# A change to a kernel

A Trainium2 kernel in raw Bass. Each change is traced through the code before it is run; then its result is given, and at the end why.

## The inputs

From the reference program:

~~~python
kernel_name = 'mk_prb_d1_jaxref_r4_0970cb'
_drawn_inputs = setup_inputs
def setup_inputs(seed: int=0):
    np.random.seed(seed)
    _w = jnp.asarray
    def _L0_attn_setup():
        import jax, jax.numpy as jnp
        import numpy as np
        B, L, D = (2, 512, 256)
        H, HD = (16, 64)
        LD = 64
        key = jax.random.key(seed)
        ks = jax.random.split(key, 6)
        s = lambda fan_in: 1.0 / np.sqrt(fan_in)
        x_bld = jax.random.normal(ks[0], (B, L, D), dtype=jnp.float32)
        Wq = jax.random.normal(ks[1], (D, H, HD), dtype=jnp.float32) * s(D)
        Wkv_down = jax.random.normal(ks[2], (D, LD), dtype=jnp.float32) * s(D)
        Wk_up = jax.random.normal(ks[3], (LD, H, HD), dtype=jnp.float32) * s(LD)
        Wv_up = jax.random.normal(ks[4], (LD, H, HD), dtype=jnp.float32) * s(LD)
        Wout = jax.random.normal(ks[5], (H, HD, D), dtype=jnp.float32) * s(H * HD)
        return {'x_bld': x_bld, 'Wq': Wq, 'Wkv_down': Wkv_down, 'Wk_up': Wk_up, 'Wv_up': Wv_up, 'Wout': Wout}
    _L0_attn_in = _L0_attn_setup()
    def _L0_ffn_setup():
        import jax, jax.numpy as jnp
        import numpy as np
        D_MODEL = 256
        key = jax.random.key(seed)
        k_x, k_w, k_a1, k_a2 = jax.random.split(key, 4)
        x = jax.random.normal(k_x, (4, 512, D_MODEL), dtype=jnp.float32)
        weight = jax.random.normal(k_w, (D_MODEL, D_MODEL), dtype=jnp.float32) * 0.02
        aux_weight1 = jax.random.normal(k_a1, (D_MODEL, D_MODEL), dtype=jnp.float32) * 0.02
        aux_weight2 = jax.random.normal(k_a2, (D_MODEL, D_MODEL), dtype=jnp.float32) * 0.02
        bias = jnp.zeros((D_MODEL,), dtype=jnp.float32)
        return {'x': x, 'weight': weight, 'aux_weight1': aux_weight1, 'aux_weight2': aux_weight2, 'bias': bias}
    _L0_ffn_in = _L0_ffn_setup()
    _d = {'L0_attn_x_bld': _L0_attn_in['x_bld'], 'L0_attn_Wq': _L0_attn_in['Wq'], 'L0_attn_Wkv_down': _L0_attn_in['Wkv_down'], 'L0_attn_Wk_up': _L0_attn_in['Wk_up'], 'L0_attn_Wv_up': _L0_attn_in['Wv_up'], 'L0_attn_Wout': _L0_attn_in['Wout'], 'L0_ffn_weight': _L0_ffn_in['weight'], 'L0_ffn_aux_weight1': _L0_ffn_in['aux_weight1'], 'L0_ffn_aux_weight2': _L0_ffn_in['aux_weight2'], 'L0_ffn_bias': _L0_ffn_in['bias']}
    _x0 = _d['L0_attn_x_bld']
    _d['L0_attn_x_bld'] = jax.random.normal(jax.random.fold_in(jax.random.key(seed), 1), (8, 1024, 256), dtype=_x0.dtype)
    del _x0
    return _d
def setup_inputs(seed=0):
    import zlib
    import numpy as np
    out = dict(_drawn_inputs(seed))
    spreads = {'L0_ffn_bias': (0.0, 0.1)}
    factors = {}
    for name, (base, spread) in spreads.items():
        noise = np.random.default_rng([zlib.crc32(name.encode()), seed]).standard_normal(out[name].shape)
        drawn = base * np.exp(spread * noise) if base else spread * noise
        out[name] = jnp.asarray(drawn.astype(out[name].dtype))
    for name, factor in factors.items():
        out[name] = (out[name] * factor).astype(out[name].dtype)
    return out
~~~

## The kernel

This version passes the check below. Parts that the changes do not touch are left out, as marked.

~~~python
from contextlib import ExitStack
import concourse.bass as bass
from concourse import mybir
ALU = mybir.AluOpType
ACT = mybir.ActivationFunctionType
AX = mybir.AxisListType
F32 = mybir.dt.float32
F32R = mybir.dt.float32r
P = 128
BANK = 512
LATENT = 64
HEADS, HD = 16, 64
OCTET = 8
OCTETS = HEADS // OCTET
PAIRS = OCTET // 2
MAX_BANKS = 3
LOWEST = -3.0e38
# ... lines 18 to 20 left out
BLOCKS = 8
SEGMENTS = 2 * OCTETS
UNITS = 4 * SEGMENTS
STEPS = OCTETS * BLOCKS * (BLOCKS + 1) // 2
SEG_STEPS = STEPS // SEGMENTS
AHEAD = 2
LAG = 2
ST_BANKS, PT_SLOTS, Y_SLOTS, SUM_SLOTS = 2, 4, 3, 3
# ... lines 29 to 31 left out
    return 0 if block in SEGMENT_BLOCKS[0] else 1
# ... lines 33 to 39 left out
def max_chunks(unit):
    keys = (block_of(unit) + 1) * P
    cuts = [(0, min(keys, BANK))] + ([(BANK, keys - BANK)] if keys > BANK else [])
    return [(unit, h, k0, w) for h in range(OCTET) for k0, w in cuts]
# ... lines 44 to 46 left out
def body_plan(batches):
# ... lines 48 to 51 left out
    for b in range(batches):
# ... lines 53 to 62 left out
        at = b * STEPS + 2 * SEG_STEPS
# ... lines 64 to 74 left out
    for u in range(batches * UNITS):
        last = first_step(u) + block_of(u)
# ... lines 77 to 83 left out
    for t, slot in enumerate(slots):
# ... lines 85 to 95 left out
        others = [item for item in due[t] if item[0] not in ("MT", "R", "F", "O")]
        st = [[("ST", (t, *step_of[t], g))] if t < n_steps else [] for g in range(2)]
        pv = [("PV", (t - LAG, *step_of[t - LAG]))] if LAG <= t < n_steps + LAG else []
        work = first[t] + st[0] + p1[0] + st[1] + others + p1[1] + pv + sum(p1[2:], [])
        n_chunks = len(chunks)
        on_pe = [k for k, item in enumerate(work) if item[0] not in OFF_PE]
        for k, item in enumerate(work):
            slot.append(item)
            if k in on_pe:
                done = on_pe.index(k) + 1
                while len(chunks) > (len(on_pe) - done) * n_chunks / len(on_pe):
                    slot.append(chunks.pop(0))
# ... lines 108 to 124 stand in the diff
    def __init__(self, plan):
        self.at = {}
        n = {}
        for kind, key in plan:
            group = "P0" if kind in P0_ITEMS else "P1" if kind in P1_ITEMS else kind
            for name in {group, kind}:
                self.at[name, kind, key] = n.get(name, 0)
                n[name] = n.get(name, 0) + 1
    def has(self, kind, key):
        return (kind, kind, key) in self.at
    def of(self, kind, key):
        return self.at[kind, kind, key]
    def p0(self, kind, key):
        return self.at["P0", kind, key]
    def p1(self, kind, key):
        return self.at["P1", kind, key]
def build(nc, x, Wq, Wkv_down, Wk_up, Wv_up, Wout, weight, aux1, aux2, bias, out):
    B, L, D = x.shape
    C = D // P
    IN_BODY = 2
# ... lines 145 to 147 left out
    with ctx:
        def sb(name, shape, dt=F32):
            return ctx.enter_context(nc.sbuf_tensor(name, shape, dt))
        names = []
        def sem(name):
            names.append(ctx.enter_context(nc.semaphore(name)))
            return names[-1]
# ... lines 155 to 157 left out
        k_ones = [sb(f"k_ones{i}", [LATENT + 1, L], F32R) for i in range(2)]
# ... lines 159 to 161 left out
        x_in = sb("x_in", [P, BLOCKS, D])
        xn = sb("xn", [P, BLOCKS, D])
        acc = sb("acc", [P, BLOCKS, D])
        xT_hi = sb("xT_hi", [P, C, L], F32R)
        xT_lo = sb("xT_lo", [P, C, L], F32R)
        y = sb("y", [P, Y_SLOTS, BANK])
        norm = sb("norm", [P, Y_SLOTS, BANK])
        wqk_hi = sb("wqk_hi", [P, C, HEADS * LATENT], F32R)
        wqk_lo = sb("wqk_lo", [P, C, HEADS * LATENT], F32R)
        wvo = sb("wvo", [P, HEADS // 2, D])
        wff_hi = sb("wff_hi", [P, C, D], F32R)
        wff_lo = sb("wff_lo", [P, C, D], F32R)
        wkv_hi = sb("wkv_hi", [P, C, 2 * LATENT], F32R)
        wkv_lo = sb("wkv_lo", [P, C, 2 * LATENT], F32R)
        bias_all = sb("bias_all", [P, D])
        ident = sb("ident", [P, P])
        ident_f = sb("ident_f", [P, LATENT])
        ident2 = sb("ident2", [P, LATENT], F32R)
        ones = sb("ones", [P, LATENT])
        causal = sb("causal", [P, L])
        maxima = sb("maxima", [P, 4, OCTET])
        maxima0 = sb("maxima0", [P, 4, OCTET])
        neg_rows = sb("neg_rows", [OCTET, 4, P], F32R)
        ff = sb("ff", [P, 4, D])
        stats = sb("stats", [P, BLOCKS, 6])
        mean_var = sb("mean_var", [P, BLOCKS, 2])
        ln = sb("ln", [P, 5, BLOCKS])
# ... lines 189 to 199 stand in the diff
        sqrt_done = sem("sqrt_done")
        xn_ready = sem("xn_ready")
        p0_full = sem("p0_full")
        p0_hi = sem("p0_hi")
        p0_free = sem("p0_free")
        q_twice = [sem(f"q_twice{j}") for j in range(PAIRS)]
        max_full = sem("max_full")
        max_free = sem("max_free")
        max_joined = sem("max_joined")
        row_ready = sem("row_ready")
        row_placed = [sem(f"row_placed{i}") for i in range(4)]
        st_full = sem("st_full")
        exp_done = sem("exp_done")
        pool_done = sem("pool_done")
        pv_done = sem("pv_done")
        y_copied = sem("y_copied")
        p1_full = sem("p1_full")
        p1_free = sem("p1_free")
        recip_done = sem("recip_done")
        y_normal = sem("y_normal")
        tanh_done = sem("tanh_done")
        ff_added = sem("ff_added")
        stored = [sem(f"stored{s}") for s in range(2)]
        wq_in = probs[:, 0:2, :].rearrange("p a n -> p (a n)").rearrange("p (c n) -> p c n", c=C)
        wqT = probs[:, 2:4, :].rearrange("p a n -> p (a n)").rearrange("p (j d) -> p j d", d=D)
        wk_in, wv_in = p_sum[0:LATENT, 0, :], p_sum[0:LATENT, 1, :]
        acc_flat = acc[:, :, :].rearrange("p a n -> p (a n)")
        wkT = acc_flat[:, 0:512].rearrange("p (j n) -> p j n", n=LATENT)
# ... lines 228 to 394 stand in the diff
                for c in chunks:
                    for n, (a, b) in enumerate(((0, 0), (0, 1), (1, 0))):
                        last = nc.tensor.matmul(dst, weights(a, c), moving(b, c),
                                                start=(c == 0 and n == 0),
# ... lines 399 to 410 stand in the diff
                    seg, par = unit // 4 % 2, unit // UNITS % 2
                    blk = slice(kb * P, (kb + 1) * P)
                    if g == 0 and s == 0 and count.has("MT", unit):
                        n = count.of("MT", unit)
                        pe.wait_ge(row_placed[n % 4], 16 * (n // 4 + 1))
# ... lines 416 to 418 left out
                    bank = st_bank[n % ST_BANKS]
                    nc.tensor.matmul(bank, k_hilo[par][:, blk],
# ... lines 421 to 425 left out
                elif kind == "PV":
                    t, unit, s = key
                    par = unit // UNITS % 2
                    for g in range(2):
# ... lines 430 to 435 left out
                        last = nc.tensor.matmul(y_bank[g * LATENT:(g + 1) * LATENT, :],
# ... lines 437 to 461 left out
                elif kind == "R":
# ... lines 463 to 465 left out
                    for g in range(2):
                        part = slice(g * BANK, (g + 1) * BANK)
                        src = (probs[:, last_step % PT_SLOTS, part] if block_of(key) == 0
                               else p_sum[:, key % SUM_SLOTS, part])
                        last = nc.tensor.matmul(p1_bank[g * LATENT:(g + 1) * LATENT, :], ones[:, :],
                                                src, start=True, stop=True)
                    last.then_inc(p1_full, 1)
                    n_p1 += 1
                elif kind in ("O0", "O"):
# ... lines 475 to 477 left out
                    for j in (0, 1) if kind == "O0" else (2, 3):
                        last = nc.tensor.matmul(p1_bank[:, 0:D], norm[:, key % Y_SLOTS, j * P:(j + 1) * P],
# ... lines 480 to 484 left out
                elif kind == "F":
                    p1_ready()
                    tok = slice(key[1] * P, (key[1] + 1) * P)
                    three_passes(p1_bank[:, 0:D], lambda a, c: (xT_hi, xT_lo)[a][:, c, tok],
                                 lambda b, c: (wff_hi, wff_lo)[b][:, c, :]).then_inc(p1_full, 1)
                    n_p1 += 1
                elif kind == "T":
                    p0_ready()
                    b, c, half = key
                    pe.wait_ge(xn_ready, count.of("LN3", b) + 1)
                    for k in range(4):
                        last = nc.tensor.transpose(p0_bank[:, k * P:(k + 1) * P],
                                                   xn[:, 4 * half + k, c * P:(c + 1) * P],
                                                   ident[:, :])
                    last.then_inc(p0_full, 1)
                    n_p0 += 1
# ... lines 501 to 506 stand in the diff
                                        chunks=[0 if kind == "K0" else 1])
                    if kind == "K":
                        last.then_inc(p0_full, 1)
# ... lines 510 to 523 stand in the diff
                    last = three_passes(p0_bank, lambda a, c: (wqk_hi, wqk_lo)[a][:, c, at:at + P],
                                        lambda b, c: x_blocks((xT_hi, xT_lo)[b], c, seg),
                                        chunks=[0 if kind == "Q0" else 1])
                    if kind == "Q":
                        last.then_inc(p0_full, 1)
                        n_p0 += 1
                if kind == "MAX":
                    n_max_of[key[0]] = n_max
        n_max_of = {}
# ... lines 533 to 541 stand in the diff
            for kind, key in plan:
                if kind == "ST":
                    t, unit, s, g = key
                    old = t - PT_SLOTS
                    act.wait_ge(st_full, 2 * t + g + 1)
                    if g == 0 and old >= 0:
# ... lines 548 to 550 left out
                        if diagonal and block_of(old_unit) == 0:
                            act.wait_ge(p1_full, count.p1("R", old_unit) + 1)
# ... lines 553 to 559 left out
                elif kind == "PV" and key[2] == block_of(key[1]):
# ... lines 561 to 564 left out
                    nc.scalar.activation(y[:, unit % Y_SLOTS, :], y_bank, ACT.Copy).then_inc(y_copied, 1)
                elif kind == "MT":
                    act.wait_ge(p1_full, count.p1(kind, key) + 1)
# ... lines 568 to 570 left out
                    nc.scalar.activation(neg_rows[:, n % 4, :], p1_bank[0:OCTET, 0:P], ACT.Copy,
                                         scale=-1.0).then_inc(p1_free, 1)
                elif kind == "R":
                    act.wait_ge(p1_full, count.p1(kind, key) + 1)
                    if key >= Y_SLOTS:
                        act.wait_ge(p1_full, count.p1("O", key - Y_SLOTS) + 1)
                    nc.scalar.activation(norm[:, key % Y_SLOTS, :], p1_bank,
                                         ACT.Copy).then_inc(p1_free, 1)
                elif kind == "FT":
                    n = count.of("F", key)
# ... lines 581 to 591 stand in the diff
                                             ACT.Copy).then_inc(p0_hi, 2)
                    elif kind == "K":
                        par, tok = key[0] % 2, slice(key[1] * HALF, (key[1] + 1) * HALF)
                        nc.scalar.activation(k_hilo[par][:, tok], p0_bank,
                                             ACT.Copy).then_inc(p0_hi, 1)
                        nc.scalar.activation(k_ones[par][0:LATENT, tok], p0_bank[0:LATENT, :],
                                             ACT.Copy).then_inc(p0_hi, 1)
                    elif kind == "KN":
                        nc.scalar.activation(
                            latent[key % 2][:, :, :].rearrange("p b n -> p (b n)"), p0_bank,
                            ACT.Copy).then_inc(p0_hi, 2)
                    elif kind == "Q":
                        seg, j = key
                        segment_left(seg)
                        for g in range(2):
# ... lines 607 to 614 stand in the diff
                nonlocal n_chain
                n_chain += 1
                ins.then_inc(ln_chain, 1)
                dve.wait_ge(ln_chain, n_chain)
            for kind, key in plan:
                if kind == "MAX":
                    unit, h, k0, w = key
                    dve.wait_ge(max_full, n_max + 1)
                    bank = max_bank[n_max % MAX_BANKS][:, 0:w]
                    if h == 0 and k0 == 0 and count.has("MT", unit - 4):
                        dve.wait_ge(p1_full, count.p1("MT", unit - 4) + 1)
                    if k0 + w == (block_of(unit) + 1) * P:
                        nc.vector.tensor_tensor_reduce(
                            bank, bank, causal[:, L - w:L], 1.0, LOWEST, ALU.add,
                            ALU.max, maxima[:, unit % 4, h:h + 1]).then_inc(max_free, 1)
# ... lines 630 to 652 left out
                elif kind == "O":
# ... lines 654 to 657 left out
                    else:
                        dve.wait_ge(p1_free, count.p1("O", key - OCTET) + 1)
                    nc.vector.tensor_tensor(acc[:, i, :], acc[:, i, :], p1_bank[:, 0:D],
                                            ALU.add).then_inc(p1_free, 1)
                elif kind == "F":
                    n = count.of("F", key)
                    dve.wait_ge(p1_full, count.p1(kind, key) + 1)
                    if n >= 2:
                        dve.wait_ge(tanh_done, n - 1)
                    nc.vector.tensor_tensor(ff[:, n % 2, :], bias_all[:, :], p1_bank[:, 0:D],
                                            ALU.add).then_inc(p1_free, 1)
                elif kind == "FA":
                    b, i = key
                    n = count.of("FA", key)
                    dve.wait_ge(tanh_done, n + 1)
                    if b > 0:
# ... lines 674 to 682 stand in the diff
                    for i in range(BLOCKS):
                        last = nc.vector.bn_aggr(mean_var[:, i, :], stats[:, i, :])
                    chained(last)
                    nc.vector.tensor_scalar(ln[:, 0, :], mean_var[:, :, 1], EPS, None,
                                            ALU.add).then_inc(var_ready, 1)
                elif kind == "LN3":
                    dve.wait_ge(sqrt_done, count.of("LN2", key) + 1)
                    chained(nc.vector.reciprocal(ln[:, 2, :], ln[:, 1, :]))
                    chained(nc.vector.tensor_tensor(ln[:, 3, :], ln[:, 2, :], ln[:, 2, :],
                                                    ALU.mult))
                    chained(nc.vector.tensor_tensor(ln[:, 4, :], ln[:, 3, :], ln[:, 0, :],
                                                    ALU.mult))
                    chained(nc.vector.tensor_scalar(ln[:, 3, :], ln[:, 4, :], -0.5, 1.5, ALU.mult,
                                                    ALU.add))
                    chained(nc.vector.tensor_tensor(ln[:, 1, :], ln[:, 2, :], ln[:, 3, :],
                                                    ALU.mult))
                    for i in range(BLOCKS):
                        last = nc.vector.tensor_scalar(xn[:, i, :], x_in[:, i, :],
                                                       mean_var[:, i, 0:1], ln[:, 1, i:i + 1],
# ... lines 702 to 708 stand in the diff
                        nc.vector.tensor_tensor(xT_lo[:, c, tok], p0_bank,
                                                xT_hi[:, c, tok].bitcast(F32),
                                                ALU.subtract).then_inc(p0_free, 1)
                    elif kind == "KL":
                        par, tok = key[0] % 2, slice(key[1] * HALF, (key[1] + 1) * HALF)
                        nc.vector.tensor_tensor(k_hilo[par][LATENT:P, tok], p0_bank[LATENT:P, :],
                                                k_hilo[par][LATENT:P, tok].bitcast(F32),
                                                ALU.subtract).then_inc(p0_free, 1)
                    elif kind == "KN":
                        dve.sem_inc(p0_free, 1)
                    elif kind == "QL":
                        seg, j = key
                        for g in range(2):
                            rows = slice(g * LATENT, (g + 1) * LATENT)
                            last = nc.vector.tensor_tensor(
# ... lines 724 to 726 left out
        def gpsimd_program(pool, plan):
            count = Count(plan)
            for kind, key in plan:
# ... lines 730 to 735 left out
                if s == 0:
                    v = probs[:, slot, part].rearrange("p (h q) -> p h q", q=P)
                    nc.gpsimd.affine_select(
                        out=v, in_=v, pattern=[[0, 4], [1, P]], compare_op=ALU.is_ge, fill=0.0,
                        base=0, channel_multiplier=-1).then_inc(pool_done, 1)
# ... lines 741 to 753 left out
        def sync_program(sp, plan, turn):
            count = Count(plan)
            for kind, key in plan:
# ... lines 757 to 771 left out
                elif kind == "O" and octet_of(key) == 1:
                    i = block_of(key)
                    sp.wait_ge(p1_free, count.p1(kind, key) + 1)
                    sp.dma_start(out_by_turn[turn, key // UNITS, i * P:(i + 1) * P, :],
                                 acc[:, i, :]).then_inc(stored[segment_kind(i)], 16)
                elif kind == "X":
                    sp.wait_ge(ff_added, BLOCKS * key)
                    at = (turn + key // IN_BODY) % (B // IN_BODY) if key >= IN_BODY else turn
                    nxt = x_by_turn[at, key % IN_BODY]
                    sp.dma_start(x_in[:, :, :], nxt.rearrange("(i p) d -> p i d", p=P)
                                 ).then_inc(x_loaded, 16)
            for j in range(PAIRS):
                sp.wait_ge(q_twice[j], 32 * sum(k == "Q" and key[1] == j for k, key in plan))
            turned = sum(k == "MT" for k, _ in plan)
            for i in range(min(4, turned)):
                sp.wait_ge(row_placed[i], 16 * ((turned - i + 3) // 4))
            outputs = sum(k == "O" and octet_of(u) == 1 for k, u in plan)
# ... lines 789 to 816 stand in the diff
    import numpy as np
    import concourse.bacc as bacc
    from concourse.bass_utils import run_bass_kernel_spmd
    nc = bacc.Bacc("TRN2", target_bir_lowering=False, num_devices=1)
    arrays, args = {}, []
    for name in _INS:
        a = np.ascontiguousarray(inputs[name])
        arrays[f"in_{name}"] = a
        args.append(nc.dram_tensor(f"in_{name}", a.shape, F32, kind="ExternalInput").ap())
    shape = arrays["in_L0_attn_x_bld"].shape
# ... lines 827 to 830 left out
~~~

## The check

Each version is built for the chip and then run in the instruction-level simulator with its race detector on. The run must end, and the outputs must be finite and agree with the reference within bounds. A version can fail by a data race, a semaphore race, a deadlock, NaN or inf, wrong values, a read of memory that it has not written, or a refusal by the build. The simulator fills memory that was never written with NaN and refuses most reads of bytes that still belong to an earlier tile.

## Change 1, to the kernel above

~~~diff
--- before.py
+++ after.py
@@ -108,17 +108,18 @@
         slot += chunks
     return [item for slot in slots for item in slot]
 def first_plan():
-    plan = [("LN1", 0), ("LN2", 0), ("LN3", 0)]
+    plan = [("LN1", 0), ("LN2", 0), ("W", "constants"), ("LN3", 0), ("W", "turn wq"),
+            ("T", (0, 0, 0)), ("W", "fold wqk")]
     for k in range(4):
-        plan += [("T", (0, k // 2, k % 2)), ("TL", (0, k // 2, k % 2))]
+        plan += [("T", (0, k // 2, k % 2))] * (k > 0) + [("TL", (0, k // 2, k % 2))]
     for k in range(2):
         plan += two_parts("K", (0, k)) + [("KL", (0, k))]
     plan.append(("KN", 0))
     for j in range(PAIRS):
         plan += two_parts("Q", (0, j)) + [("QL", (0, j))]
-    for u in range(AHEAD):
-        plan += [("MAX", c) for c in max_chunks(u)] + [("MT", u)]
-    return plan
+    maxima = [[("MAX", c) for c in max_chunks(u)] for u in range(AHEAD)]
+    return (plan + [("W", "turn others")] + maxima[0] + [("W", "fold wvo"), ("MT", 0)] + maxima[1]
+            + [("W", "fold wff"), ("MT", 1)])
 P0_ITEMS = ("T", "K", "KN", "Q")
 P1_ITEMS = ("MT", "R", "O", "F")
 class Count:
@@ -189,11 +190,16 @@
         ps = ctx.enter_context(nc.psum_tensor("ps", [P, 8, BANK], F32))
         st_bank = [ps[:, i, :] for i in range(ST_BANKS)]
         max_bank = [ps[:, ST_BANKS + i, :] for i in range(MAX_BANKS)]
-        y_bank, p0_bank, p1_bank = ps[:, 5, :], ps[:, 6, :], ps[:, 7, :]
-        loaded = sem("loaded")
-        dve_did = sem("dve_did")
-        pe_did = sem("pe_did")
-        pool_did = sem("pool_did")
+        y_bank, p1_bank = ps[:, 5, :], ps[:, 7, :]
+        wq_banks = [ps[:, n, :] for n in (2, 3, 4, 7)]
+        wk_bank = ps[:, 5, :]
+        wkv_loaded = sem("wkv_loaded")
+        wqk_loaded = sem("wqk_loaded")
+        others_loaded = sem("others_loaded")
+        consts_made = sem("consts_made")
+        w_full = sem("w_full")
+        w_copied = sem("w_copied")
+        w_split = sem("w_split")
         x_loaded = sem("x_loaded")
         ln_chain = sem("ln_chain")
         var_ready = sem("var_ready")
@@ -228,167 +234,172 @@
         wvT = acc_flat[:, 512:1024].rearrange("p (j n) -> p j n", n=LATENT)
         aux12 = acc_flat[:, 1024:1536].rearrange("p (c n) -> p c n", c=C)
         wT = acc_flat[:, 1536:2048].rearrange("p (c n) -> p c n", c=C)
-        wout_in = xn
+        wout_in = xn[:, :, :]
         w_in = y[:, 0, :].rearrange("p (c n) -> p c n", c=C)
         aux1_in = y[:, 1, :].rearrange("p (c n) -> p c n", c=C)
         aux2_in = y[:, 2, :].rearrange("p (c n) -> p c n", c=C)
         aux1T = norm[:, 0, :].rearrange("p (c n) -> p c n", c=C)
         wkv_in = norm[:, 1, 0:C * LATENT].rearrange("p (c n) -> p c n", c=C)
-        with nc.Block() as block:
-            @block.sync
-            def _(sp):
-                for dst, src in (
-                    (wq_in, Wq.rearrange("(c p) h k -> p c (h k)", p=P)),
-                    (wk_in, Wk_up.rearrange("c h k -> c (h k)")),
-                    (wv_in, Wv_up.rearrange("c h k -> c (h k)")),
-                    (aux1_in, aux1.rearrange("(c p) n -> p c n", p=P)),
-                    (w_in, weight.rearrange("(c p) n -> p c n", p=P)),
-                    (aux2_in, aux2.rearrange("(c p) n -> p c n", p=P)),
-                    (wout_in[:, :, :], Wout.rearrange("(j a) k o -> (a k) j o", a=2)),
-                    (wkv_in, Wkv_down.rearrange("(c p) n -> p c n", p=P)),
-                    (bias_all[:, :], bias.rearrange("(a n) -> a n", a=1).broadcast_to([P, D])),
-                    (x_in[:, :, :], x[0].rearrange("(i p) d -> p i d", p=P)),
-                ):
-                    sp.dma_start(dst, src).then_inc(loaded, 16)
-                sp.wait_ge(loaded, 160)
-            @block.gpsimd
-            def _(pool):
-                nc.gpsimd.memset(ident[:, :], 0.0).then_inc(pool_did, 1)
-                nc.gpsimd.memset(ident_f[:, :], 0.0).then_inc(pool_did, 1)
-                nc.gpsimd.memset(causal[:, :], 0.0).then_inc(pool_did, 1)
-                pool.wait_ge(pool_did, 3)
-                nc.gpsimd.affine_select(
-                    out=ident[:, :], in_=ident[:, :], pattern=[[-1, P]], compare_op=ALU.not_equal,
-                    fill=1.0, base=0, channel_multiplier=1).then_inc(pool_did, 1)
-                nc.gpsimd.affine_select(
-                    out=ident_f[:, :], in_=ident_f[:, :], pattern=[[-1, LATENT]],
-                    compare_op=ALU.not_equal, fill=1.0, base=0, channel_multiplier=1,
-                ).then_inc(pool_did, 1)
-                pool.wait_ge(pool_did, 5)
-                nc.gpsimd.affine_select(
-                    out=ident_f[:, :], in_=ident_f[:, :], pattern=[[-1, LATENT]],
-                    compare_op=ALU.not_equal, fill=1.0, base=-LATENT, channel_multiplier=1,
-                ).then_inc(pool_did, 1)
-                nc.gpsimd.affine_select(
-                    out=causal[:, L - P:L], in_=causal[:, L - P:L], pattern=[[-1, P]],
-                    compare_op=ALU.is_ge, fill=LOWEST, base=0, channel_multiplier=1,
-                ).then_inc(pool_did, 1)
-            @block.tensor
-            def _(pe):
-                pe.wait_ge(loaded, 160)
-                pe.wait_ge(pool_did, 7)
-                for j in range(HEADS // 2):
-                    for c in range(C):
-                        at = (j % 2) * D + c * P
-                        nc.tensor.transpose(ps[:, j // 2, at:at + P], wq_in[:, c, j * P:(j + 1) * P],
-                                            ident[:, :]).then_inc(pe_did, 1)
-                for n, w in ((4, wk_in), (5, wv_in)):
-                    for j in range(HEADS // 2):
-                        nc.tensor.transpose(ps[:, n, j * LATENT:(j + 1) * LATENT],
-                                            w[:, j * P:(j + 1) * P],
-                                            ident[0:LATENT, 0:LATENT]).then_inc(pe_did, 1)
-                for n, w in ((6, aux1_in), (7, w_in)):
-                    for k in range(C):
-                        for c in range(C):
-                            at = k * D + c * P
-                            nc.tensor.transpose(ps[:, n, at:at + P], w[:, c, k * P:(k + 1) * P],
-                                                ident[:, :]).then_inc(pe_did, 1)
-                pe.wait_ge(dve_did, 8)
-                for c in range(C):
-                    for k in range(C):
-                        nc.tensor.matmul(ps[:, 0, c * D:(c + 1) * D], aux1T[:, k, c * P:(c + 1) * P],
-                                         aux2_in[:, k, :], start=(k == 0),
-                                         stop=(k == C - 1)).then_inc(pe_did, 1)
-                for c in range(C):
-                    for h in range(HEADS):
-                        r = (h % 2) * HD
-                        at = (h // 2) * LATENT
-                        nc.tensor.matmul(ps[:, 2 + 2 * c + h % 2, at:at + LATENT],
-                                         wqT[r:r + HD, h // 2, c * P:(c + 1) * P],
-                                         wkT[r:r + HD, h // 2, :], start=True,
-                                         stop=True).then_inc(pe_did, 1)
-                for h in range(OCTET):
-                    r = (h % 2) * HD
-                    at = (h // 2 % 2) * D
-                    nc.tensor.matmul(ps[r:r + LATENT, 6 + h // 4, at:at + D],
-                                     wvT[r:r + HD, h // 2, :], wout_in[r:r + HD, h // 2, :],
-                                     start=True, stop=True).then_inc(pe_did, 1)
-                pe.wait_ge(dve_did, 8 + 1 + 8 + 2)
-                for c in range(C):
-                    for k in range(C):
-                        nc.tensor.matmul(ps[:, 1, c * D:(c + 1) * D], wT[:, k, c * P:(c + 1) * P],
-                                         aux12[:, k, :], start=(k == 0),
-                                         stop=(k == C - 1)).then_inc(pe_did, 1)
-                for h in range(OCTET, HEADS):
-                    r = (h % 2) * HD
-                    at = (h // 2 % 2) * D
-                    nc.tensor.matmul(ps[r:r + LATENT, 4 + h // 4, at:at + D],
-                                     wvT[r:r + HD, h // 2, :], wout_in[r:r + HD, h // 2, :],
-                                     start=True, stop=True).then_inc(pe_did, 1)
-            @block.vector
-            def _(dve):
-                turned = HEADS // 2 * C + HEADS + 2 * C * C
-                pe_first = turned + C * C + C * HEADS + OCTET
-                dve.wait_ge(pe_did, turned)
-                wqT_flat = wqT.rearrange("p j d -> p (j d)")
-                for n in range(4):
-                    nc.vector.tensor_copy(wqT_flat[:, n * BANK:(n + 1) * BANK],
-                                          ps[:, n, :]).then_inc(dve_did, 1)
-                nc.vector.tensor_copy(acc_flat[:, 0:512], ps[:, 4, :]).then_inc(dve_did, 1)
-                nc.vector.tensor_copy(acc_flat[:, 512:1024], ps[:, 5, :]).then_inc(dve_did, 1)
-                nc.vector.tensor_copy(norm[:, 0, :], ps[:, 6, :]).then_inc(dve_did, 1)
-                nc.vector.tensor_copy(acc_flat[:, 1536:2048], ps[:, 7, :]).then_inc(dve_did, 1)
-                dve.wait_ge(pe_did, pe_first)
-                nc.vector.tensor_copy(acc_flat[:, 1024:1536], ps[:, 0, :]).then_inc(dve_did, 1)
-                done = 9
-                for c in range(C):
-                    for g in range(2):
-                        hi, lo = (w[:, c, :].rearrange("p (j g n) -> p j g n", g=2, n=LATENT)
-                                  [:, :, g, :] for w in (wqk_hi, wqk_lo))
-                        bank = ps[:, 2 + 2 * c + g, :].rearrange("p (j n) -> p j n", n=LATENT)
-                        nc.vector.tensor_scalar(hi, bank, HD ** -0.5, None,
-                                                ALU.mult).then_inc(dve_did, 1)
-                        done += 1
-                        dve.wait_ge(dve_did, done)
-                        nc.vector.scalar_tensor_tensor(
-                            out=lo, in0=bank, scalar=HD ** -0.5,
-                            in1=hi.bitcast(F32), op0=ALU.mult,
-                            op1=ALU.subtract).then_inc(dve_did, 1)
-                        done += 1
-                for n in range(2):
-                    nc.vector.tensor_copy(wvo[:, 2 * n:2 * n + 2, :].rearrange("p j d -> p (j d)"),
-                                          ps[:, 6 + n, :]).then_inc(dve_did, 1)
-                    done += 1
-                dve.wait_ge(pe_did, pe_first + C * C + OCTET)
-                for n in range(2):
-                    nc.vector.tensor_copy(
-                        wvo[:, 4 + 2 * n:6 + 2 * n, :].rearrange("p j d -> p (j d)"),
-                        ps[:, 6 + n, :]).then_inc(dve_did, 1)
-                    done += 1
-                wff_hi_flat = wff_hi[:, :, :].rearrange("p c n -> p (c n)")
-                nc.vector.tensor_copy(wff_hi_flat, ps[:, 1, :]).then_inc(dve_did, 1)
-                dve.wait_ge(dve_did, done + 1)
-                nc.vector.tensor_tensor(wff_lo[:, :, :].rearrange("p c n -> p (c n)"), ps[:, 1, :],
-                                        wff_hi_flat.bitcast(F32), ALU.subtract).then_inc(dve_did, 1)
-                for r in range(2):
-                    cols = slice(r * LATENT, (r + 1) * LATENT)
-                    nc.vector.tensor_copy(wkv_hi[:, :, cols], wkv_in).then_inc(dve_did, 1)
-                    dve.wait_ge(dve_did, done + 3 + 2 * r)
-                    nc.vector.tensor_tensor(wkv_lo[:, :, cols], wkv_in,
-                                            wkv_hi[:, :, cols].bitcast(F32),
-                                            ALU.subtract).then_inc(dve_did, 1)
-                nc.vector.tensor_copy(ident2[:, :], ident_f[:, :]).then_inc(dve_did, 1)
-                nc.vector.memset(ones[:, :], 1.0).then_inc(dve_did, 1)
-                for i in range(2):
-                    nc.vector.tensor_scalar(k_ones[i][LATENT:LATENT + 1, :], causal[64:65, :], 0.0,
-                                            1.0, ALU.mult, ALU.add).then_inc(dve_did, 1)
-        nc.all_engine_barrier(sems_to_clear=range(names[0].num, names[-1].num + 1))
         def x_blocks(xT, c, seg):
             v = xT[:, c, :].rearrange("p (a b q) -> p a b q", a=2, b=4)
             return v[:, :, 0:4:3, :] if seg % 2 == 0 else v[:, :, 1:3, :]
         def columns(unit):
             return slice(PLACE[block_of(unit)] * P, (PLACE[block_of(unit)] + 1) * P)
-        def tensor_program(pe, plan):
+        def load_all(sp):
+            for dst, src, signal in (
+                (x_in[:, :, :], x[0].rearrange("(i p) d -> p i d", p=P), x_loaded),
+                (wkv_in, Wkv_down.rearrange("(c p) n -> p c n", p=P), wkv_loaded),
+                (wq_in, Wq.rearrange("(c p) h k -> p c (h k)", p=P), wqk_loaded),
+                (wk_in, Wk_up.rearrange("c h k -> c (h k)"), wqk_loaded),
+                (wv_in, Wv_up.rearrange("c h k -> c (h k)"), others_loaded),
+                (aux1_in, aux1.rearrange("(c p) n -> p c n", p=P), others_loaded),
+                (w_in, weight.rearrange("(c p) n -> p c n", p=P), others_loaded),
+                (aux2_in, aux2.rearrange("(c p) n -> p c n", p=P), others_loaded),
+                (bias_all[:, :], bias.rearrange("(a n) -> a n", a=1).broadcast_to([P, D]),
+                 others_loaded),
+                (wout_in, Wout.rearrange("(j a) k o -> (a k) j o", a=2), others_loaded),
+            ):
+                if dst is wout_in:
+                    sp.wait_ge(p0_full, 4)
+                sp.dma_start(dst, src).then_inc(signal, 16)
+        def make_constants(pool):
+            nc.gpsimd.memset(ident[:, :], 0.0).then_inc(consts_made, 1)
+            nc.gpsimd.memset(ident_f[:, :], 0.0).then_inc(consts_made, 1)
+            nc.gpsimd.memset(causal[:, :], 0.0).then_inc(consts_made, 1)
+            pool.wait_ge(consts_made, 3)
+            nc.gpsimd.affine_select(
+                out=ident[:, :], in_=ident[:, :], pattern=[[-1, P]], compare_op=ALU.not_equal,
+                fill=1.0, base=0, channel_multiplier=1).then_inc(consts_made, 1)
+            nc.gpsimd.affine_select(
+                out=ident_f[:, :], in_=ident_f[:, :], pattern=[[-1, LATENT]],
+                compare_op=ALU.not_equal, fill=1.0, base=0, channel_multiplier=1,
+            ).then_inc(consts_made, 1)
+            pool.wait_ge(consts_made, 5)
+            nc.gpsimd.affine_select(
+                out=ident_f[:, :], in_=ident_f[:, :], pattern=[[-1, LATENT]],
+                compare_op=ALU.not_equal, fill=1.0, base=-LATENT, channel_multiplier=1,
+            ).then_inc(consts_made, 1)
+            nc.gpsimd.affine_select(
+                out=causal[:, L - P:L], in_=causal[:, L - P:L], pattern=[[-1, P]],
+                compare_op=ALU.is_ge, fill=LOWEST, base=0, channel_multiplier=1,
+            ).then_inc(consts_made, 1)
+        def fold_on_pe(pe, what, p0_uses):
+            def square(bank, left, right):
+                for c in range(C):
+                    for k in range(C):
+                        last = nc.tensor.matmul(ps[:, bank, c * D:(c + 1) * D],
+                                                left[:, k, c * P:(c + 1) * P], right[:, k, :],
+                                                start=(k == 0), stop=(k == C - 1))
+                last.then_inc(w_full, 1)
+            def wvo_bank(bank, n):
+                for h in range(4 * n, 4 * n + 4):
+                    r, at = (h % 2) * HD, (h // 2 % 2) * D
+                    last = nc.tensor.matmul(ps[r:r + LATENT, bank, at:at + D],
+                                            wvT[r:r + HD, h // 2, :], wout_in[r:r + HD, h // 2, :],
+                                            start=True, stop=True)
+                last.then_inc(w_full, 1)
+            def transposes(dst, pieces):
+                for n, piece in enumerate(pieces):
+                    rows = piece.shape[0]
+                    last = nc.tensor.transpose(dst[:, n * rows:(n + 1) * rows], piece,
+                                               ident[0:rows, 0:rows])
+                last.then_inc(w_full, 1)
+            if what == "constants":
+                pe.wait_ge(consts_made, 7)
+                pe.wait_ge(w_split, CONSTANTS)
+            elif what == "turn wq":
+                pe.wait_ge(wqk_loaded, 32)
+                for n in range(4):
+                    transposes(wq_banks[n], [wq_in[:, c, j * P:(j + 1) * P]
+                                             for j in (2 * n, 2 * n + 1) for c in range(C)])
+                transposes(wk_bank, [wk_in[:, j * P:(j + 1) * P] for j in range(HEADS // 2)])
+            elif what == "fold wqk":
+                pe.wait_ge(w_copied, 5)
+                for c in range(C):
+                    for g in range(2):
+                        r = g * HD
+                        for j in range(HEADS // 2):
+                            last = nc.tensor.matmul(
+                                wq_banks[2 * c + g][:, j * LATENT:(j + 1) * LATENT],
+                                wqT[r:r + HD, j, c * P:(c + 1) * P], wkT[r:r + HD, j, :],
+                                start=True, stop=True)
+                        last.then_inc(w_full, 1)
+            elif what == "turn others":
+                pe.wait_ge(p0_free, p0_uses)
+                pe.wait_ge(others_loaded, 96)
+                transposes(ps[:, 5, :], [wv_in[:, j * P:(j + 1) * P] for j in range(HEADS // 2)])
+                for bank, w in ((0, aux1_in), (1, w_in)):
+                    transposes(ps[:, bank, :], [w[:, c, k * P:(k + 1) * P]
+                                                for k in range(C) for c in range(C)])
+            elif what == "fold wvo":
+                pe.wait_ge(w_copied, 12)
+                square(6, aux1T, aux2_in)
+                for n, bank in enumerate((5, 0, 1)):
+                    wvo_bank(bank, n)
+            elif what == "fold wff":
+                pe.wait_ge(w_copied, 14)
+                square(6, wT, aux12)
+                wvo_bank(5, 3)
+        def fold_on_act(act, what):
+            def copied(n, dst, bank, **scale):
+                act.wait_ge(w_full, n)
+                nc.scalar.activation(dst, bank, ACT.Copy, **scale).then_inc(w_copied, 1)
+            def wvo_part(n):
+                return wvo[:, 2 * n:2 * n + 2, :].rearrange("p j d -> p (j d)")
+            if what == "turn wq":
+                wqT_flat = wqT.rearrange("p j d -> p (j d)")
+                for n in range(4):
+                    copied(n + 1, wqT_flat[:, n * BANK:(n + 1) * BANK], wq_banks[n])
+                copied(5, acc_flat[:, 0:512], wk_bank)
+            elif what == "fold wqk":
+                for n in range(4):
+                    copied(6 + n, *wqk_part(wqk_hi, n), scale=HD ** -0.5)
+            elif what == "turn others":
+                copied(10, acc_flat[:, 512:1024], ps[:, 5, :])
+                copied(11, norm[:, 0, :], ps[:, 0, :])
+                copied(12, acc_flat[:, 1536:2048], ps[:, 1, :])
+            elif what == "fold wvo":
+                copied(13, acc_flat[:, 1024:1536], ps[:, 6, :])
+                for n, bank in enumerate((5, 0, 1)):
+                    copied(14 + n, wvo_part(n), ps[:, bank, :])
+            elif what == "fold wff":
+                copied(17, wff_hi[:, :, :].rearrange("p c n -> p (c n)"), ps[:, 6, :])
+                copied(18, wvo_part(3), ps[:, 5, :])
+        def wqk_part(w, n):
+            return (w[:, n // 2, :].rearrange("p (j g n) -> p j g n", g=2, n=LATENT)
+                    [:, :, n % 2, :], wq_banks[n].rearrange("p (j n) -> p j n", n=LATENT))
+        CONSTANTS = 8
+        def fold_on_dve(dve, what):
+            if what == "constants":
+                dve.wait_ge(wkv_loaded, 16)
+                dve.wait_ge(consts_made, 7)
+                both = [slice(r * LATENT, (r + 1) * LATENT) for r in range(2)]
+                for cols in both:
+                    nc.vector.tensor_copy(wkv_hi[:, :, cols], wkv_in).then_inc(w_split, 1)
+                nc.vector.tensor_copy(ident2[:, :], ident_f[:, :]).then_inc(w_split, 1)
+                nc.vector.memset(ones[:, :], 1.0).then_inc(w_split, 1)
+                for i in range(2):
+                    nc.vector.tensor_scalar(k_ones[i][LATENT:LATENT + 1, :], causal[64:65, :], 0.0,
+                                            1.0, ALU.mult, ALU.add).then_inc(w_split, 1)
+                dve.wait_ge(w_split, 2)
+                for cols in both:
+                    nc.vector.tensor_tensor(wkv_lo[:, :, cols], wkv_in,
+                                            wkv_hi[:, :, cols].bitcast(F32),
+                                            ALU.subtract).then_inc(w_split, 1)
+            elif what == "fold wqk":
+                for n in range(4):
+                    lo, bank = wqk_part(wqk_lo, n)
+                    dve.wait_ge(w_copied, 6 + n)
+                    nc.vector.scalar_tensor_tensor(
+                        out=lo, in0=bank, scalar=HD ** -0.5,
+                        in1=wqk_part(wqk_hi, n)[0].bitcast(F32), op0=ALU.mult,
+                        op1=ALU.subtract).then_inc(w_split, 1)
+            elif what == "fold wff":
+                dve.wait_ge(w_copied, 17)
+                nc.vector.tensor_tensor(wff_lo[:, :, :].rearrange("p c n -> p (c n)"), ps[:, 6, :],
+                                        wff_hi[:, :, :].rearrange("p c n -> p (c n)").bitcast(F32),
+                                        ALU.subtract).then_inc(w_split, 1)
+        def tensor_program(pe, plan, p0_banks):
             count = Count(plan)
             n_max = n_p0 = n_p1 = 0
             def three_passes(dst, weights, moving, chunks=range(C)):
@@ -399,12 +410,13 @@
                                                 stop=(c == C - 1 and n == 2))
                 return last
             def p0_ready():
-                if n_p0:
-                    pe.wait_ge(p0_free, n_p0)
+                if n_p0 >= len(p0_banks):
+                    pe.wait_ge(p0_free, n_p0 - len(p0_banks) + 1)
             def p1_ready():
                 if n_p1:
                     pe.wait_ge(p1_free, n_p1)
             for kind, key in plan:
+                p0_bank = p0_banks[n_p0 % len(p0_banks)]
                 if kind == "ST":
                     t, unit, s, g = key
                     kb = key_block(unit, s)
@@ -501,6 +513,7 @@
                 elif kind in ("K0", "K"):
                     if kind == "K0":
                         p0_ready()
+                        pe.wait_ge(p0_free, count.p0("T", (key[0], 1, 1)) + 1)
                     tok = slice(key[1] * HALF, (key[1] + 1) * HALF)
                     last = three_passes(p0_bank, lambda a, c: (wkv_hi, wkv_lo)[a][:, c, :],
                                         lambda b, c: (xT_hi, xT_lo)[b][:, c, tok],
@@ -510,14 +523,19 @@
                         n_p0 += 1
                 elif kind == "KN":
                     p0_ready()
+                    pe.wait_ge(p0_free, count.p0("K", (key, 1)) + 1)
                     for kb in range(BLOCKS):
                         last = nc.tensor.matmul(p0_bank[:, kb * LATENT:(kb + 1) * LATENT],
                                                 k_hilo[key % 2][:, kb * P:(kb + 1) * P],
                                                 ident2[:, :], start=True, stop=True)
                     last.then_inc(p0_full, 1)
                     n_p0 += 1
+                elif kind == "W":
+                    fold_on_pe(pe, key, n_p0)
                 elif kind in ("Q0", "Q"):
                     if kind == "Q0":
+                        if count.has("W", "fold wqk"):
+                            pe.wait_ge(w_split, CONSTANTS + 4)
                         p0_ready()
                     seg, j = key
                     at = (seg % SEGMENTS // 2 * PAIRS + j) * P
@@ -533,9 +551,8 @@
         def count_joined(plan, unit):
             units = [key for kind, key in plan if kind == "MT" and block_of(key) >= 4]
             return units.index(unit) + 1
-        def scalar_program(act, plan):
+        def scalar_program(act, plan, p0_banks):
             count = Count(plan)
-            n_p0 = 0
             def segment_left(seg):
                 if seg >= 2:
                     act.wait_ge(st_full, 2 * (seg - 1) * SEG_STEPS)
@@ -581,11 +598,14 @@
                     act.wait_ge(p1_free, count.p1("F", key) + 1)
                     nc.scalar.activation(ff[:, 2 + n % 2, :], ff[:, n % 2, :],
                                          ACT.Tanh).then_inc(tanh_done, 1)
+                elif kind == "W":
+                    fold_on_act(act, key)
                 elif kind == "LN2":
                     act.wait_ge(var_ready, count.of("LN1", key) + 1)
                     nc.scalar.activation(ln[:, 1, :], ln[:, 0, :], ACT.Sqrt).then_inc(sqrt_done, 1)
                 elif kind in P0_ITEMS:
                     act.wait_ge(p0_full, count.p0(kind, key) + 1)
+                    p0_bank = p0_banks[count.p0(kind, key) % len(p0_banks)]
                     if kind == "T":
                         b, c, half = key
                         nc.scalar.activation(xT_hi[:, c, half * HALF:(half + 1) * HALF], p0_bank,
@@ -607,8 +627,7 @@
                             rows = slice(g * LATENT, (g + 1) * LATENT)
                             nc.scalar.activation(q_hi[seg % 2][rows, 2 * j + g, :],
                                                  p0_bank[rows, :], ACT.Copy).then_inc(p0_hi, 1)
-                    n_p0 += 1
-        def vector_program(dve, plan):
+        def vector_program(dve, plan, p0_banks):
             count = Count(plan)
             n_max = n_chain = 0
             def chained(ins):
@@ -674,9 +693,10 @@
                         dve.wait_ge(stored[segment_kind(i)], 16 * b * BLOCKS // 2)
                     nc.vector.tensor_tensor(acc[:, i, :], x_in[:, i, :], ff[:, 2 + n % 2, :],
                                             ALU.add).then_inc(ff_added, 1)
+                elif kind == "W":
+                    fold_on_dve(dve, key)
                 elif kind == "LN1":
-                    if key > 0:
-                        dve.wait_ge(x_loaded, 16 * (count.of("LN1", key) + 1))
+                    dve.wait_ge(x_loaded, 16 * (count.of("LN1", key) + 1))
                     for i in range(BLOCKS):
                         last = nc.vector.bn_stats(stats[:, i, :], x_in[:, i, :])
                     chained(last)
@@ -702,7 +722,9 @@
                                                        ALU.subtract, ALU.mult)
                     last.then_inc(xn_ready, 1)
                 elif kind in ("TL", "KL", "KN", "QL"):
-                    dve.wait_ge(p0_hi, 2 * count.p0(kind if kind == "KN" else kind[0], key) + 2)
+                    n = count.p0(kind if kind == "KN" else kind[0], key)
+                    dve.wait_ge(p0_hi, 2 * n + 2)
+                    p0_bank = p0_banks[n % len(p0_banks)]
                     if kind == "TL":
                         b, c, half = key
                         tok = slice(half * HALF, (half + 1) * HALF)
@@ -789,28 +811,32 @@
             if outputs:
                 for s in range(2):
                     sp.wait_ge(stored[s], 16 * outputs // 2)
-        def run(plan, turn):
+        def run(plan, turn, p0_banks, load=None, make_constants=None):
             with nc.Block() as block:
                 @block.tensor
                 def _(pe):
-                    tensor_program(pe, plan)
+                    tensor_program(pe, plan, p0_banks)
                 @block.scalar
                 def _(act):
-                    scalar_program(act, plan)
+                    scalar_program(act, plan, p0_banks)
                 @block.vector
                 def _(dve):
-                    vector_program(dve, plan)
+                    vector_program(dve, plan, p0_banks)
                 @block.gpsimd
                 def _(pool):
+                    if make_constants:
+                        make_constants(pool)
                     gpsimd_program(pool, plan)
                 @block.sync
                 def _(sp):
+                    if load:
+                        load(sp)
                     sync_program(sp, plan, turn)
             nc.all_engine_barrier(sems_to_clear=range(names[0].num, names[-1].num + 1))
-        run(first_plan(), 0)
+        run(first_plan(), 0, [ps[:, 6, :], ps[:, 0, :], ps[:, 1, :]], load_all, make_constants)
         plan = body_plan(IN_BODY)
         with nc.Fori(0, B // IN_BODY) as turn:
-            run(plan, turn)
+            run(plan, turn, [ps[:, 6, :]])
 _INS = ["L0_attn_x_bld", "L0_attn_Wq", "L0_attn_Wkv_down", "L0_attn_Wk_up", "L0_attn_Wv_up",
         "L0_attn_Wout", "L0_ffn_weight", "L0_ffn_aux_weight1", "L0_ffn_aux_weight2", "L0_ffn_bias"]
 def kernel(**inputs):
~~~

### Trace

1. Diff hunks in order.
- `first_plan`: adds `("W", …)` items, moves `T (0,0,0)` before "fold wqk", and spreads the remaining folds among `MAX` and `MT`.
- PSUM and semaphores: the fixed `p0_bank` goes; `wq_banks` = banks 2, 3, 4, 7 and `wk_bank` = 5. Four semaphores go, seven arrive.
- The setup block and its barrier go. `load_all`, `make_constants`, `fold_on_pe`, `fold_on_act` and `fold_on_dve` replace them. `wout_in` is still `xn`.
- `p0_ready` handles several banks. K0 and KN get `p0_free` waits, Q0 a `w_split` wait.
- ACT and DVE pick their bank by p0 index. `LN1` always waits `x_loaded`.
- `run` takes `p0_banks`: [6, 0, 1] first, [6] in the body.

2. Loads. `x_loaded` 16 is awaited by LN1, `wkv_loaded` 16 by DVE "constants", `wqk_loaded` 32 = two DMAs. `others_loaded` receives wv, aux1, w, aux2, bias, wout: 6 × 16 = 96, the awaited value. Every wait is for the full total, so the partial-count hazard the Trainium skill describes for DMAs sharing a semaphore (DMA: Bandwidth & Descriptors) does not arise. No load is left unwaited at the final barrier.

3. `xn` now holds both normalised x and Wout. Can the Wout DMA overwrite xn before PE reads it? SP runs `sp.wait_ge(p0_full, 4)`. Only the four T items come first among p0 uses, each incrementing on its last transpose, and the page on TensorE states that matmuls complete in program order. T itself waited `xn_ready`, so the DVE writes are ordered too. `dst is wout_in` compares the same object, because the name is bound once.

4. Constants. Pool makes 7 increments, awaited by PE and DVE. DVE increments `w_split` by 2 copies + ident2 + ones + 2 k_ones = 6, then 2 subtractions = 8 = `CONSTANTS`. `dve.wait_ge(w_split, 2)` comes after six issued instructions; could a later one supply the 2? All increments come from one strict-FIFO engine, so the first two are the `wkv_hi` copies, which are what is needed.

5. `w_full` by PE: turn wq 4 + 1 = 5; fold wqk to 9; turn others to 12; fold wvo 1 + 3 to 16; fold wff to 18. ACT's `copied` arguments are 1–5, 6–9, 10–12, 13–16, 17–18, in that order, so `w_copied` reaches the same numbers.

6. The wq banks. Turn wq writes 2, 3, 4, 7, 5. Fold wqk overwrites 2, 3, 4, 7 after `w_copied` 5, when ACT has read all five. Each bank holds only one row half (`r = g * HD`), so the row tiles do not share a bank. ACT writes hi from bank n, and DVE waits `6 + n` before reading the same bank and hi; the two engines never read one bank together. Index n maps to c = n // 2, g = n % 2, matching `wq_banks[2 * c + g]`.

7. Next users of these banks are MAX (2, 3, 4) and MT (7). Q0 waits `w_split` 8 + 4 = 12 on the PE queue, after the last DVE read of bank 7, and both items come later.

8. p0 rotation. Indices: T 0–3, K 4–5, KN 6, Q 7–10. With three banks, index n waits `p0_free` ≥ n − 2, which is the release of index n − 3. T3 returns to bank 6 and waits 1. K at 4 is in bank 0 and K0 also waits for T (1,1), index 3, hence 4. K0 and K share a bank since `n_p0` advances only at K. KN waits 6, so both KL are finished. Q at 7, bank 0, waits 5; Q at 9, bank 6, waits 7; Q at 10, bank 0, waits 8. ACT and DVE compute the same index modulo 3.

9. KN's release is `dve.sem_inc`, a sequencer operation. Can it overtake a KL's release? PE issued KN only after `p0_free` reached 6, and DVE waits for KN's `p0_hi`, so KL was complete. K also reads all of xT: the extra wait for 4 covers lo and, through `p0_hi`, hi.

10. Turn others: `pe.wait_ge(p0_free, p0_uses)` has `n_p0` = 11, so banks 6, 0, 1 are clear. Bank 5 was emptied at `w_copied` 5. The wv pieces are [64, 128], eight at 64 columns; aux1 and w give four at 128. The column order matches the removed `k * D + c * P`. This wait also puts all Q copies ahead of the MAX items on PE.

11. Fold wvo waits 12: banks 5, 0, 1 have been copied, and `aux1T`, `wvT`, `wT` are written. It writes 6, 5, 0, 1. Fold wff waits 14: 13 is `aux12` leaving bank 6, 14 is bank 5. It rewrites just those two. `wvo_part(0..3)` covers all eight pairs. Even heads write partitions 0–63 and odd heads 64–127, so the two row tiles are in different quadrants of a bank. Single start-and-stop matmuls need no sums kept in a shared bank.

12. SBUF lifetimes: wqT is `probs[:, 2:4]` against wq_in `probs[:, 0:2]`; wkT, wvT, aux12 and wT are separate quarters of `acc`; aux1T and wkv_in are different `norm` slots. The body reuses these after the barrier.

13. Could the queues block each other? DVE: LN1, constants, LN3, fold wqk, TL. ACT: LN2, turn wq copies, T0, fold wqk. PE: constants needs DVE's 8 after LN1; turn wq; T0 needs LN3, which needs only ACT's LN2 before it; fold wqk needs ACT's five copies. T1 to T3 then need TL0, after DVE's fold wqk. SP passes `p0_full` 4 and sends Wout long before turn others asks for it. Later ACT holds fold wvo then MT 0, which PE issues in that order; DVE's wait for 17 follows its MAX of unit 1. No cycle is visible.

14. Body: one bank gives `n_p0 >= 1` → wait `n_p0`, the former rule. K0's lookup needs a T with the same batch key in the plan; the lines placing it are left out, but X and the T/K key forms point to keys counted together. LN1's widened wait changes only key 0. New ACT operands are PSUM reads with SBUF fp32 or f32r writes, legal there.

15. Forecast: nothing found fails. The riskiest access is Wout's DMA into `xn`, closed by `sp.wait_ge(p0_full, 4)`; next is reuse of banks 0, 1 and 6, closed by `pe.wait_ge(p0_free, p0_uses)`. The remaining doubt lies in left-out lines for MAX, Q on SP, and the body plan. A pass is expected.

Verdict before the run: it passes the check (chance of passing: 84 in 100).

### Result

The version passed the check.

## Why change 1 passed

A near version failed with a data race:

~~~text
RaceCondition: Single-core race (core 0)
READ(xT_hi) without proper synchronization with prior op WRITE(xT_hi) which is Activation instruction #13, but this READ is only synchronized with Activation instructions through #12.
Prior Instruction I-333 : ACT Activation out=[dt.float32r@xT_hi_set+1024:[[2048, 128], [1, 512]]] in=[dt.float32@ps_set+512:[[4096, 128], [1, 512]], 0, 1, 0] func=ActivationFunctionType.Copy  update:S[p0_hi]+=2
[cut]
~~~

From that version to this one:

~~~diff
--- before.py
+++ after.py
@@ -514,4 +514,5 @@
                     if kind == "K0":
                         p0_ready()
+                        pe.wait_ge(p0_free, count.p0("T", (key[0], 1, 1)) + 1)
                     tok = slice(key[1] * HALF, (key[1] + 1) * HALF)
                     last = three_passes(p0_bank, lambda a, c: (wkv_hi, wkv_lo)[a][:, c, :],
@@ -523,4 +524,5 @@
                 elif kind == "KN":
                     p0_ready()
+                    pe.wait_ge(p0_free, count.p0("K", (key, 1)) + 1)
                     for kb in range(BLOCKS):
                         last = nc.tensor.matmul(p0_bank[:, kb * LATENT:(kb + 1) * LATENT],
~~~

The weak place is the rotation of the p0 bank. With three banks, `p0_ready` waits for `n_p0 - len(p0_banks) + 1`. At `n_p0` 4, the first K use, that is 2: it frees bank 0 but covers only the first two T uses. The first `K` reads chunk 1, half 0 of `xT_hi`, made by T (0, 1, 0), index 2. `pe.wait_ge(p0_free, count.p0("T", (key[0], 1, 1)) + 1)` asks for 4 instead, so all four TL, and the ACT copies they waited for, are done.

The message fits. `xT_hi_set+1024` is chunk 1, half 0, and `ps_set+512` is bank 1. On ACT, LN2, five turn copies, T0, four fold copies, T1 and T2 make T2 number 13; T1 is 12, the last one ordered by a wait of 2. The reader is not printed; likely the first `K` matmuls.

The second line does the same for KN: `p0_ready` gives 4, while both KL need 6. No run shows that one alone.

The kernel before the change had one bank, where `pe.wait_ge(p0_free, n_p0)` supplied both orders. The rule comes from the code: a wait sized for bank reuse orders data that passes through SBUF only for the producers that it covers.

The trace in hindsight. The forecast was right. Step 8 decided it: "K0 also waits for T (1,1), index 3, hence 4" and "KN waits 6". Both recount correctly, against 2 and 4 from `p0_ready` alone. Two phrases are false. Step 9: "K also reads all of xT". Item `K` reads chunk 1 of one half; the four K0 and K items together read everything. The wait for 4 still suffices. Step 13: "T1 to T3 then need TL0". With three banks `p0_ready` makes no wait at `n_p0` 1 and 2, so only T3 waits for TL0, as step 8 had it; the extra dependencies assumed do not change the finding of no cycle. Step 15 ranked the Wout load and bank reuse as riskiest and left out the data order of K0. Step 14 guessed at the body plan ("point to keys counted together"). The pass settles that guess, the left-out MAX, Q and SP lines, and the open "no cycle is visible" for the simulator only; chip not run.

To carry over. When a single rotating PSUM bank becomes several, check whether the old bank-free wait also ordered SBUF data between consecutive uses, and recount for each reader which producers the loosened wait still covers.
